# A change to a kernel

A Trainium2 kernel in raw Bass. Each change is traced through the code before it is run; then its result is given, and at the end why.

## The inputs

From the reference program:

~~~python
kernel_name = 'mk_conv_seq_d2_conv_nchw512_39b11b'
~~~

The reference program's inputs, by name, type and shape:

~~~text
x: float32 [8, 512, 32, 32]
L0_conv_norm_w: float32 [512]
L0_conv_norm_b: float32 [512]
L0_conv_qkv_w: float32 [1536, 512]
L0_conv_qkv_b: float32 [1536]
L0_conv_proj_w: float32 [512, 512]
L0_conv_proj_b: float32 [512]
L1_conv_gn_gamma: float32 [512]
L1_conv_gn_beta: float32 [512]
L1_conv_q_w: float32 [512, 512]
L1_conv_q_b: float32 [512]
L1_conv_k_w: float32 [512, 512]
L1_conv_k_b: float32 [512]
L1_conv_v_w: float32 [512, 512]
L1_conv_v_b: float32 [512]
L1_conv_proj_w: float32 [512, 512]
L1_conv_proj_b: float32 [512]
~~~

## The kernel

This version passes the check below. Parts that the changes do not touch are left out, as marked.

~~~python
from contextlib import ExitStack
import numpy as np
import concourse.bass as bass
from concourse import mybir
F32 = mybir.dt.float32
F16 = mybir.dt.float16
ALU = mybir.AluOpType
ACT = mybir.ActivationFunctionType
AX = mybir.AxisListType
ABSMAX = bass.bass_isa.ReduceOp.max
P = 128
B, C, T = 8, 512, 1024
CT = C // P
TT = T // P
HALF = 512
HEADS = 8
CH = C // HEADS
PAIRS = HEADS // 2
GROUP = C // 32
EPS0, EPS1 = 1e-5, 1e-6
WSC = 512.0
ZSC = 64.0
QSC = 1.0 / (WSC * ZSC * 2)
PSC = 4096.0
UNITS_PAIR = 2 * TT
UNITS0 = PAIRS * UNITS_PAIR
UNITS = UNITS0 + TT
QUARTERS = TT // 2
PV_PAIR = QUARTERS
PV0 = PAIRS * PV_PAIR
PVS = PV0 + 2 * QUARTERS
FILL = 6
G_PROJ0 = (PAIRS - 1) * FILL
G_PROJ1 = G_PROJ0 + CT
G_G = G_PROJ1 + CT
G_U = G_G + 2 * CT
G_NEXT = G_U + TT
GROUPS = G_NEXT + FILL
SPLITS = GROUPS - 2 * CT
STACK_INC = 4 * 16
V_INC = W_INC = 2 * 16
LAG0 = 3
PV_LAG = UNITS_PAIR // QUARTERS + LAG0
STEPS0 = UNITS_PAIR + PV_LAG + 1
AHEAD = 7
SLOTS = 4
def spread_chunks(first_step, per_step):
    steps, n = {}, 0
    for st, k in enumerate(per_step, first_step):
        steps[st] = [divmod(n + i, 4) for i in range(k)]
        n += k
    return steps
FILL_CHUNKS = spread_chunks(AHEAD, (2,) * 8 + (2, 2, 1, 1, 1, 1))
PROJ_CHUNKS = spread_chunks(17, (2, 2, 2, 2, 2, 3, 3))
NEXT_CHUNKS = spread_chunks(4, (4,) * FILL)
NEXT_AHEAD = {9: (0, 1), 10: (2,), 11: (3, 4, 5, 6)}
STEPS1 = TT + 4
def finished(chunks, st):
    return [j for j, i in chunks.get(st, ()) if i == 3]
def group_count(b, m):
    return b * GROUPS + (FILL + m + 1)
def split_count(b, m):
    return b * SPLITS + (FILL + (m if m < G_PROJ0 else m - 2 * CT) + 1)
def unit_count(b, n):
    return b * UNITS + (n + 1)
def staged_pv(b, v):
    return b * PVS + (v + 2)
def used_pv(b, v):
    return b * PVS + (v + 3)
def pair_unit(u):
    return (u % 4) // 2, 2 * (u // 4) + u % 2
def build(nc, x, w, y, consts, scratch, scratch_b):
    ctx = ExitStack()
    with ctx:
        def sb(name, cols, dt=F32):
            return ctx.enter_context(nc.sbuf_tensor(name, [P, cols], dt))
        def sem(name):
            return ctx.enter_context(nc.semaphore(name))
        def f16(ap):
            return ap.bitcast(F16)
        xin = sb("xin", CT * T)
        r2 = sb("x1_att", 2 * CT * T)
        r1 = sb("probs_t", 8192)
# ... lines 84 to 92 left out
        wm1 = sb("wm1", 2 * CT * C, F16)
        wu1 = sb("wu1", 2 * CT * C, F16)
# ... lines 95 to 97 left out
        small = sb("small", 160)
        xin_v = xin[:, :].rearrange("p (c t) -> p c t", c=CT)
# ... lines 100 to 119 left out
        wp0_v = wp0[:, :].rearrange("p (s c o) -> p s c o", s=2, c=CT)
        wm1_v = wm1[:, :].rearrange("p (s c o) -> p s c o", s=2, c=CT)
        wu1_v = wu1[:, :].rearrange("p (s c o) -> p s c o", s=2, c=CT)
        ident = cst[:, 0:P]
        gavg = cst[:, P:2 * P]
        w0t = r2[:, 0:6144].rearrange("p (c o) -> p c o", c=CT)
        wp0t = r2[:, 6144:8192].rearrange("p (c o) -> p c o", c=CT)
        wq1, wk1, wv1 = (r3[:, 2048 * i:2048 * i + 2048].rearrange("p (j c) -> p j c", j=CT) for i in range(3))
        m_raw = z0buf[:, 0:2048].rearrange("p (c o) -> p c o", c=CT)
        u_raw = z0buf[:, 2048:4096].rearrange("p (c o) -> p c o", c=CT)
        wp1t = globuf[:, :].rearrange("p (c o) -> p c o", c=CT)
        gain_row = stgbuf[:, 0:C]
        w0s = [f16(r1[:, 3072 * s:3072 * s + 3072]).rearrange("p (c n j o) -> p c n j o", c=CT, n=3, j=PAIRS)
               for s in range(2)]
        gain0, shift0 = vec[:, 0:4], vec[:, 4:8]
        bqkv, bp0_in = vec[:, 8:20], vec[:, 20:24]
        gain1, shift1 = vec[:, 24:28], vec[:, 28:32]
        bq1, bv1, bp1_in = vec[:, 32:36], vec[:, 36:40], vec[:, 40:44]
        b_qkv = small[:, 0:12]
        b_g = small[:, 12:16]
        b_out1 = small[:, 16:20]
        b_out0 = small[:, 20:24]
        tops = small[:, 24:28]
        inv = small[:, 28:32]
        exp_scale = small[:, 32:34]
        out_scale = small[:, 34:36]
        b_qk = small[:, 36:44].rearrange("p (n j) -> p n j", n=2)
        tmp = small[:, 52:76]
# ... lines 148 to 157 left out
        scores = ctx.enter_context(nc.psum_tensor("scores", [P, 2, 2, HALF], F32))
        trans = ctx.enter_context(nc.psum_tensor("transposed", [P, 2, T], F16))
        pv = ctx.enter_context(nc.psum_tensor("pv", [P, HALF], F32))
        proj = ctx.enter_context(nc.psum_tensor("proj", [P, HALF], F32))
        loaded0, loaded1, loadedv = sem("loaded0"), sem("loaded1"), sem("loadedv")
        bank_filled, bank_read = sem("bank_filled"), sem("bank_read")
        bias_sums, bias0_ready, bias_proj = sem("bias_sums"), sem("bias0_ready"), sem("bias_proj")
        tops_in, tops_out = sem("tops_in"), sem("tops_out")
        setup_chain = sem("setup_chain")
        w0_split, w0_stored = sem("w0_split"), sem("w0_stored")
        pvs_full, pvs_used = sem("pvs_full"), sem("pvs_used")
        with nc.Block() as block:
            @block.sync
            def _(sp):
                for dst, name in ((wq1, "q1"), (wk1, "k1"), (wv1, "v1"), (wp1t, "p1_t")):
                    sp.dma_start(dst, w[name].rearrange("(j p) c -> p j c", p=P)).then_inc(loaded1, 16)
                sp.dma_start(vec[:, 0:44], w["vectors"]).then_inc(loadedv, 16)
                sp.dma_start(cst[:, :], consts).then_inc(loadedv, 16)
                sp.dma_start(gain_row, w["gain1"].rearrange("(a n) -> a n", a=1).broadcast_to([P, C])).then_inc(loadedv, 16)
                for dst, name in ((w0t, "qkv_t"), (wp0t, "p0_t")):
                    sp.dma_start(dst, w[name].rearrange("(j p) c -> p j c", p=P)).then_inc(loaded0, 16)
                sp.wait_ge(w0_split, 1)
                for s in range(2):
                    for p in range(PAIRS + 1):
                        sp.dma_start(scratch[p, :, s * 1536:s * 1536 + 1536].rearrange("p (c n o) -> p c n o", c=CT, n=3),
                                     w0s[s][:, :, :, p % PAIRS, :]).then_inc(w0_stored, 16)
                for p in range(PAIRS + 1):
                    sp.dma_start(scratch_b[p], b_qk[:, :, p % PAIRS], allow_slow_non_contiguous=True).then_inc(w0_stored, 16)
                sp.wait_ge(w0_stored, 3 * (PAIRS + 1) * 16)
            @block.gpsimd
            def _(pool):
                nc.gpsimd.memset(neg_half, -0.5).then_inc(pvs_used, 2)
                pool.wait_ge(tops_in, 1)
                nc.gpsimd.partition_all_reduce(tops, tmp[:, 0:4], P, ABSMAX).then_inc(tops_out, 1)
            @block.tensor
            def _(pe):
                banks = [scores[:, k // 2, k % 2, :] for k in range(4)]
                fill = 0
                pe.wait_ge(loaded1, 4 * 16)
                for a_nat, b_v in ((wq1, wk1), (wv1, wp1t)):
                    for c in range(CT):
                        if fill >= 4:
                            pe.wait_ge(bank_read, fill - 3)
                        for k in range(CT):
                            last = nc.tensor.matmul(banks[fill % 4], a_nat[:, k, c * P:c * P + P], b_v[:, k, :],
                                                    start=(k == 0), stop=(k == CT - 1))
                        last.then_inc(bank_filled, 1)
                        fill += 1
                pe.wait_ge(loadedv, 3 * 16)
                pe.wait_ge(loaded0, 2 * 16)
                pe.wait_ge(bank_read, 2 * CT)
                for o in range(12):
                    for c in range(CT):
                        nc.tensor.matmul(proj[:, o:o + 1], w0t[:, c, o * P:o * P + P], shift0[:, c:c + 1],
                                         start=(c == 0), stop=(c == CT - 1))
                for o in range(CT):
                    cols = slice(o * P, o * P + P)
                    for k, (a, v) in enumerate([(m_raw, shift1), (wk1, bq1)]):
                        for c in range(CT):
                            nc.tensor.matmul(proj[:, 12 + o:13 + o], a[:, c, cols], v[:, c:c + 1],
                                             start=(k + c == 0), stop=(k == 1 and c == CT - 1))
                for o in range(CT):
                    cols = slice(o * P, o * P + P)
                    for k, (a, v) in enumerate([(u_raw, shift1), (wp1t, bv1)]):
                        for c in range(CT):
                            last = nc.tensor.matmul(proj[:, 16 + o:17 + o], a[:, c, cols], v[:, c:c + 1],
                                                    start=(k + c == 0), stop=(k == 1 and c == CT - 1))
                last.then_inc(bias_sums, 1)
                pe.wait_ge(bias0_ready, 1)
                for o in range(CT):
                    for c in range(CT):
                        last = nc.tensor.matmul(pv[:, o:o + 1], wp0t[:, c, o * P:o * P + P], b_qkv[:, 8 + c:9 + c],
                                                start=(c == 0), stop=(c == CT - 1))
                last.then_inc(bias_proj, 1)
            @block.scalar
            def _(act):
                banks = [scores[:, k // 2, k % 2, :] for k in range(4)]
                for n, d in enumerate([raw[:, c, :] for raw in (m_raw, u_raw) for c in range(CT)]):
                    act.wait_ge(bank_filled, n + 1)
                    nc.scalar.activation(d, banks[n % 4], ACT.Copy).then_inc(bank_read, 1)
                act.wait_ge(loadedv, 3 * 16)
                nc.scalar.activation(ident16[:, :], ident, ACT.Copy).then_inc(pvs_full, 1)
            @block.vector
            def _(dve):
                chain = 0
                def step(ins):
                    nonlocal chain
                    chain += 1
                    ins.then_inc(setup_chain, 1)
                    dve.wait_ge(setup_chain, chain)
                v = nc.vector
                dve.wait_ge(loadedv, 3 * 16)
                dve.wait_ge(bias_sums, 1)
                v.tensor_tensor(b_qkv, proj[:, 0:12], bqkv, ALU.add).then_inc(bias0_ready, 1)
                dve.wait_ge(bias0_ready, 1)
                step(v.tensor_tensor(b_g, proj[:, 12:16], gain1, ALU.mult))
                step(v.tensor_tensor(b_out1, proj[:, 16:20], bp1_in, ALU.add))
                for c in range(CT):
                    step(v.tensor_scalar(m_raw[:, c, :], m_raw[:, c, :], gain1[:, c:c + 1], None, ALU.mult))
                    step(v.tensor_tensor(m_raw[:, c, :], m_raw[:, c, :], gain_row, ALU.mult))
                    step(v.tensor_scalar(u_raw[:, c, :], u_raw[:, c, :], gain1[:, c:c + 1], None, ALU.mult))
                for c in range(CT):
                    step(v.tensor_reduce(tmp[:, 8 + c:9 + c], w0t[:, c, :], AX.X, ALU.max, apply_absolute_value=True))
                step(v.tensor_tensor(tmp[:, 8:12], tmp[:, 8:12], gain0, ALU.mult))
                step(v.tensor_reduce(tmp[:, 0:1], tmp[:, 8:12], AX.X, ALU.max, apply_absolute_value=True))
                step(v.tensor_reduce(tmp[:, 4:5], b_qkv, AX.X, ALU.max, apply_absolute_value=True))
                step(v.tensor_reduce(tmp[:, 1:2], wp0t, AX.XY, ALU.max, apply_absolute_value=True))
                step(v.tensor_reduce(tmp[:, 2:3], m_raw, AX.XY, ALU.max, apply_absolute_value=True))
                step(v.tensor_reduce(tmp[:, 5:6], b_g, AX.X, ALU.max, apply_absolute_value=True))
                step(v.tensor_reduce(tmp[:, 3:4], u_raw, AX.XY, ALU.max, apply_absolute_value=True))
                step(v.tensor_tensor(tmp[:, 0:1], tmp[:, 0:1], tmp[:, 4:5], ALU.max))
                v.tensor_tensor(tmp[:, 2:3], tmp[:, 2:3], tmp[:, 5:6], ALU.max).then_inc(tops_in, 1)
                dve.wait_ge(tops_out, 1)
                step(v.tensor_scalar(tops, tops, 1e-30, None, ALU.max))
                step(v.reciprocal(inv, tops))
                step(v.tensor_scalar(tmp[:, 0:4], inv, 0.5, None, ALU.mult))
                step(v.tensor_scalar(small[:, 36:44], b_qkv[:, 0:8], tmp[:, 0:1], None, ALU.mult))
                step(v.tensor_scalar(b_g, b_g, tmp[:, 2:3], None, ALU.mult))
                dve.wait_ge(bias_proj, 1)
                step(v.tensor_tensor(b_out0, pv[:, 0:4], bp0_in, ALU.add))
                step(v.tensor_tensor(tmp[:, 4:5], tops[:, 0:1], tops[:, 0:1], ALU.mult))
                step(v.tensor_scalar(exp_scale[:, 0:1], tmp[:, 4:5], 4.0 / CH ** 0.5, None, ALU.mult))
                step(v.tensor_scalar(exp_scale[:, 1:2], tops[:, 2:3], 2.0 / (ZSC * C ** 0.5), None, ALU.mult))
                step(v.tensor_tensor(tmp[:, 5:6], tops[:, 0:1], tops[:, 1:2], ALU.mult))
                step(v.tensor_scalar(out_scale[:, 0:1], tmp[:, 5:6], 2.0 / WSC, None, ALU.mult))
                step(v.tensor_scalar(out_scale[:, 1:2], tops[:, 3:4], 2.0 / PSC, None, ALU.mult))
                step(v.tensor_scalar(inv, inv, WSC, None, ALU.mult))
                step(v.tensor_scalar(tmp[:, 0:4], gain0, inv[:, 0:1], None, ALU.mult))
                for c in range(CT):
                    step(v.tensor_scalar(w0t[:, c, :], w0t[:, c, :], tmp[:, c:c + 1], None, ALU.mult))
                step(v.tensor_copy(w0s[0].rearrange("p c n j o -> p (c n j o)"), w0t.rearrange("p c o -> p (c o)")))
                v.tensor_tensor(w0s[1].rearrange("p c n j o -> p (c n j o)"), w0t.rearrange("p c o -> p (c o)"),
                                w0s[0].rearrange("p c n j o -> p (c n j o)"), ALU.subtract).then_inc(w0_split, 1)
                for k, (raw, pair) in enumerate(((wp0t, wp0_v), (m_raw, wm1_v), (u_raw, wu1_v))):
                    step(v.tensor_scalar(raw, raw, inv[:, k + 1:k + 2], None, ALU.mult))
                    step(v.tensor_copy(pair[:, 0], raw))
                    step(v.tensor_tensor(pair[:, 1], raw, pair[:, 0], ALU.subtract))
        x_loaded, y_stored = sem("x_loaded"), sem("y_stored")
        w_loaded = sem("w_loaded")
        stack_a, stack_b, v_moved = sem("stack_a"), sem("stack_b"), sem("v_moved")
        scores_done, neg_max_done, bias_done = sem("scores_done"), sem("neg_max_done"), sem("bias_done")
# ... lines 299 to 308 left out
        GN_CHAIN = 10
        def per_batch(eng, body):
            with eng.Fori(0, B - 1) as b:
                body(b, False)
            body(B - 1, True)
        def per_pair(eng, b, body):
            with eng.Fori(0, PAIRS - 1) as p:
                body(p, False)
            body(PAIRS - 1, True)
        def probs_t_of(u, s):
            head, tile = pair_unit(u)
            return probs_t[:, (u // 4) % 2, head, s, :, (tile % 2) * P:(tile % 2) * P + P]
        def free_within(v0):
            def free(u):
                return v0 + u // 4 - 1 if u % 4 == 0 and u >= 8 else None
            return free
        def free_across(v0):
            return lambda u: v0 - 1 if u == 0 else None
        def free_next_batch(v0):
            return lambda u: v0 if u == 2 else v0 - 2 if u == 0 else None
        def free1(v0, u):
            return v0 + 2 * (u // 2 - 1) if u % 2 == 0 and u >= 4 else None
        def free_nothing(u):
            return None
        def back(u):
            return SLOTS
        def back_first(u):
            return SLOTS if u >= SLOTS else None
        def back_next_batch(u):
            return 2 if u < 2 else SLOTS
        with nc.Block() as block:
            @block.sync
            def _(sp):
                def stacks_of(head, done):
                    rows = slice(head * CH, head * CH + CH)
                    low, high = slice(0, CH), slice(CH, P)
                    for dst, src in ((stacks[low, 1:3, head], qk_nat[rows, 1, :, :]),
                                     (stacks[high, 1:3, head], qk_nat[rows, 1, :, :]),
                                     (stacks[low, 0, head], qk_nat[rows, 0, 0, :]),
                                     (stacks[high, 0, head], qk_nat[rows, 0, 1, :])):
                        sp.dma_start(dst, src).then_inc(done, 16)
                def move_v(*halves):
                    for s in halves:
                        sp.dma_start(v_cur[:, s], v_nat[:, s]).then_inc(v_moved, 16)
                def load_x(b):
                    sp.dma_start(xin_v, x[b].rearrange("(c p) t -> p c t", p=P)).then_inc(x_loaded, 16)
                def load_w(p):
                    sp.dma_start(f16(wcurbuf[:, 0:1536]), scratch[p]).then_inc(w_loaded, 16)
                    sp.dma_start(b_cur, scratch_b[p]).then_inc(w_loaded, 16)
                load_x(0)
                load_w(0)
                sp.wait_ge(stg_used, 4)
                stacks_of(0, stack_a)
# ... lines 362 to 365 left out
                def batch(b, last):
                    def pair(p, last_pair):
                        bp = b * UNITS + p * UNITS_PAIR
                        if not last_pair:
# ... lines 370 to 383 left out
                    for q in range(QUARTERS):
# ... lines 385 to 391 left out
                        sp.dma_start(y[b].rearrange("(c p) t -> p c t", p=P)[:, :, cols], x1[:, :, cols])\
                          .then_inc(y_stored, 16)
                    if not last:
                        sp.wait_ge(stg_used, group_count(b, G_NEXT + 5))
                        load_w(1)
                        move_v(0)
                    sp.wait_ge(y_stored, (b * QUARTERS + QUARTERS) * 16)
                    if not last:
                        move_v(1)
                per_batch(sp, batch)
            @block.tensor
            def _(pe):
                THREE = ((0, 0), (0, 1), (1, 0))
                def products(out, terms, first, last):
                    for i, (lhs, rhs) in enumerate(terms):
                        for k, (a, c) in enumerate(THREE):
                            mm = nc.tensor.matmul(out, lhs(a), rhs(c), start=(first and i + k == 0),
                                                  stop=(last and i == len(terms) - 1 and k == 2))
                    return mm
                def group(out, terms):
                    return products(out, terms, True, True)
                def qkv_chunk(j, i):
                    if j < 4:
                        n, cols = (1, 0)[j // 2], slice((j % 2) * HALF, (j % 2) * HALF + HALF)
                        return products(proj[:, :], [(lambda s: w_cur[:, s, i, n, :], lambda s: z0[:, s, i, cols])],
                                        i == 0, i == 3)
                    rows = slice((4 * (j - 4) + i) * P, (4 * (j - 4) + i) * P + P)
                    return group(proj[:, i * P:i * P + P],
                                 [(lambda s, c=c: z0[:, s, c, rows], lambda s, c=c: w_cur[:, s, c, 2, :])
                                  for c in range(CT)])
                def qkv_chunks(chunks, count):
                    for j, i in chunks:
                        if i == 0:
                            pe.wait_ge(stg_full, count + j)
                        mm = qkv_chunk(j, i)
                        if i == 3:
                            mm.then_inc(group_done, 1)
                def transpose(n, slot, s, first=False):
                    ready, done, kept = ((hi_done, trans_hi, kept_hi), (lo_done, trans_lo, kept_lo))[s]
                    src = (probs_hi, probs_lo)[s]
                    if not first:
                        pe.wait_ge(kept, n - 1)
                    pe.wait_ge(ready, n)
                    for j in range(TT):
                        last = nc.tensor.transpose(trans[:, s, j * P:j * P + P], src[slot][:, j * P:j * P + P],
                                                   ident16[:, :])
                    last.then_inc(done, 1)
                def scores0(n0, st, moved, prologue=False):
                    head, tile = pair_unit(st)
# ... lines 441 to 451 left out
                def unit_step(n0, st, moved, prologue=False, between=lambda: None):
                    if st < UNITS_PAIR:
                        scores0(n0, st, moved, prologue)
                    u = st - LAG0
                    if 0 <= u < UNITS_PAIR:
                        transpose(n0 + (u + 1), u % SLOTS, 0, first=prologue and u == 0)
                    between()
                    if 0 <= u < UNITS_PAIR:
                        transpose(n0 + (u + 1), u % SLOTS, 1, first=prologue and u == 0)
                def gn_sums(n):
                    for k in range(2):
                        pe.wait_ge(gn_in, 2 * n + (k + 1))
                        nc.tensor.matmul(proj[:, k * CT:k * CT + CT], gavg,
                                         gn[:, 0, :] if k == 0 else gn[:, 3, :],
                                         start=True, stop=True).then_inc(gn_out, 1)
                gn_sums(0)
                pe.wait_ge(z_done0, CT)
# ... lines 469 to 479 left out
                def batch(b, last):
                    def pair(p, last_pair):
                        n0 = b * UNITS + p * UNITS_PAIR
                        v0 = b * PVS + p * PV_PAIR
                        m0 = b * GROUPS + p * FILL + FILL
                        moved = b * PAIRS + p + 1
                        def pv_chunk(st):
                            for q in range(QUARTERS):
                                j = st - (4 * q + PV_LAG)
                                if 0 <= j < 4:
# ... lines 490 to 503 left out
                                    if j == 3:
                                        mm.then_inc(pv_done, 1)
                        def fill(st):
                            pv_chunk(st)
                            if not last_pair:
# ... lines 509 to 527 left out
                    def out_proj_chunk(o, half, bank, i):
                        cols = slice(half * HALF, half * HALF + HALF)
                        return products(bank[:, :], [(lambda s: wp0_v[:, s, i, o * P:o * P + P],
                                                      lambda s: att[:, s, i, cols])], i == 0, i == 3)
# ... lines 532 to 606 left out
            @block.scalar
            def _(act):
                def exponentials(n, par, slot, layer, back):
                    act.wait_ge(bias_done, n)
                    if back is not None:
                        act.wait_ge(lo_done, n - back)
                    nc.scalar.activation(probs32[slot], scores[:, par, :, :].rearrange("p a t -> p (a t)"), ACT.Exp,
                                         bias=exp_bias[:, par:par + 1], scale=exp_scale[:, layer:layer + 1],
                                         accum_out=row_sum[:, par:par + 1]).then_inc(exp_done, 1)
                def rescale(n, par, slot):
                    act.wait_ge(inv_done, n)
                    nc.scalar.activation(probs32[slot], probs32[slot], ACT.Copy, scale=row_inv[:, par:par + 1])\
                      .then_inc(rescaled, 1)
                def keep_lo(n, dst, free):
                    act.wait_ge(trans_lo, n)
                    if free is not None:
                        act.wait_ge(pv_done, free)
                    nc.scalar.activation(dst, trans[:, 1, :].rearrange("p (j t) -> p j t", j=TT), ACT.Copy)\
                      .then_inc(kept_lo, 1)
                def unit_step(n0, st, free, back, between=lambda: None):
                    u = st - 1
                    if 0 <= u < UNITS_PAIR and u % 2 == 0:
                        rescale(n0 + (u + 1), 0, u % SLOTS)
                    if st < UNITS_PAIR:
                        exponentials(n0 + (st + 1), st % 2, st % SLOTS, 0, back(st))
                    between()
                    u = st - LAG0
                    if 0 <= u < UNITS_PAIR:
                        keep_lo(n0 + (u + 1), probs_t_of(u, 1), free(u))
                def stage(count, m, src, scale, bias, two_back=True):
                    act.wait_ge(group_done, count)
                    if two_back:
                        act.wait_ge(stg_used, count - 2)
                    if bias is None:
                        nc.scalar.activation(stg[:, m % 2, :], src, ACT.Copy, scale=scale).then_inc(stg_full, 1)
                    else:
                        nc.scalar.activation(stg[:, m % 2, :], src, ACT.Identity, scale=scale, bias=bias)\
                          .then_inc(stg_full, 1)
                def qkv_stage(count, j, two_back=True):
                    n = (1, 0)[j // 2] if j < 4 else None
                    bias = None if n is None else b_cur[:, n:n + 1]
                    stage(count, j, proj[:, :], QSC, bias, two_back)
                def normalise(src, count, first=False):
                    act.wait_ge(z_coef, count)
                    for half in range(2):
                        for c in range(CT):
                            if half == 1:
                                act.wait_ge(z_done0, (count - 1) * CT + (c + 1))
                            elif not first:
                                act.wait_ge(z_done1, (count - 2) * CT + (c + 1))
                            nc.scalar.activation(zst[:, c, :], src[:, c, half * HALF:half * HALF + HALF], ACT.Identity,
                                                 scale=gn[:, 8, c:c + 1], bias=gn[:, 9, c:c + 1]).then_inc(z32_done, 1)
                act.wait_ge(x_loaded, 16)
                normalise(xin_v, 1, first=True)
                for j in range(FILL):
# ... lines 662 to 664 left out
                def batch(b, last):
                    def pair(p, last_pair):
                        n0 = b * UNITS + p * UNITS_PAIR
                        v0 = b * PVS + p * PV_PAIR
                        m0 = b * GROUPS + p * FILL + FILL
                        def others(st):
                            for q in range(QUARTERS):
                                if st == 4 * q + PV_LAG + 3:
                                    act.wait_ge(pv_done, v0 + (q + 1))
                                    act.wait_ge(pvs_used, v0 + (q + 1))
                                    nc.scalar.activation(pvs[:, q % 2, 0:256], pv[:, 0:256], ACT.Copy, scale=1.0 / PSC)\
# ... lines 676 to 737 left out
                def row_max(n, par, layer):
                    dve.wait_ge(scores_done, n)
                    v.tensor_reduce(neg_max[:, par:par + 1], scores[:, par, :, :], AX.XY, ALU.max, negate=True)\
                     .then_inc(neg_max_done, 1)
                    dve.wait_ge(neg_max_done, n)
                    v.tensor_scalar(exp_bias[:, par:par + 1], neg_max[:, par:par + 1], exp_scale[:, layer:layer + 1],
                                    None, ALU.mult).then_inc(bias_done, 1)
                def row_inverse(n, par):
                    dve.wait_ge(exp_done, n)
                    v.tensor_scalar(row_scaled[:, par:par + 1], row_sum[:, par:par + 1], 1.0 / PSC, None, ALU.mult)\
                     .then_inc(sum_scaled, 1)
                    dve.wait_ge(sum_scaled, n)
                    v.reciprocal(row_inv[:, par:par + 1], row_scaled[:, par:par + 1]).then_inc(inv_done, 1)
                def split(n, h, par, slot, back):
                    if par == 1:
                        dve.wait_ge(inv_done, n)
                        v.tensor_scalar(probs32[slot], probs32[slot], row_inv[:, par:par + 1], None, ALU.mult)\
                         .then_inc(rescaled_odd, 1)
                        dve.wait_ge(rescaled_odd, h)
                    else:
                        dve.wait_ge(rescaled, h)
                    if back is not None:
                        dve.wait_ge(trans_hi, n - back)
                    v.tensor_copy(probs_hi[slot], probs32[slot]).then_inc(hi_done, 1)
                def keep_hi(n, dst, free):
                    dve.wait_ge(trans_hi, n)
                    if free is not None:
                        dve.wait_ge(pv_done, free)
                    v.tensor_copy(dst, trans[:, 0, :].rearrange("p (j t) -> p j t", j=TT)).then_inc(kept_hi, 1)
                def unit_step(n0, h0, st, free, back):
                    if 0 <= st - 1 < UNITS_PAIR:
                        row_inverse(n0 + st, (st - 1) % 2)
                    if st < UNITS_PAIR:
                        row_max(n0 + (st + 1), st % 2, 0)
                    if 0 <= st - 1 < UNITS_PAIR:
                        split(n0 + st, h0 + ((st - 1) // 2 + 1), (st - 1) % 2, (st - 1) % SLOTS, back(st - 1))
                    u = st - LAG0
                    if 0 <= u < UNITS_PAIR:
                        keep_hi(n0 + (u + 1), probs_t_of(u, 0), free(u))
                def group_hi(dst, m, count):
                    dve.wait_ge(stg_full, count)
                    v.tensor_copy(dst, stg[:, m % 2, :]).then_inc(stg_hi, 1)
                def qkv_hi(j, count):
                    if j < 4:
                        cols = slice((j % 2) * HALF, (j % 2) * HALF + HALF)
                        group_hi(qk_nat[:, (1, 0)[j // 2], 0, cols], j, count)
                    else:
                        group_hi(v_nat[:, 0, 4 * (j - 4):4 * (j - 4) + 4, :].rearrange("p j c -> p (j c)"), j, count)
                def stats(src, c, half):
                    v.bn_stats(gn_stats[:, c * 12 + half * 6:c * 12 + half * 6 + 6],
                               src[:, c, half * HALF:half * HALF + HALF]).then_inc(gn_chain, 1)
# ... lines 789 to 791 left out
                    def step(ins):
                        done[0] += 1
                        ins.then_inc(gn_chain, 1)
                        dve.wait_ge(gn_chain, base + done[0])
# ... lines 796 to 819 left out
                def norm_split(dst, k):
                    for half in range(2):
                        cols = slice(half * HALF, half * HALF + HALF)
                        for c in range(CT):
                            n = k * 2 * CT + (half * CT + c + 1)
                            dve.wait_ge(z32_done, n)
                            v.tensor_copy(dst[:, 0, c, cols], zst[:, c, :]).then_inc(z_hi, 1)
                            if half == 0:
                                dve.wait_ge(z_hi, n)
                                v.tensor_tensor(dst[:, 1, c, cols], zst[:, c, :], dst[:, 0, c, cols], ALU.subtract)\
                                 .then_inc(z_done0, 1)
                def all_stats(src):
                    for c in range(CT):
                        for half in range(2):
                            stats(src, c, half)
# ... lines 835 to 904 left out
                def group_lo(lo, hi, m, count):
                    pool.wait_ge(stg_hi, count)
                    g.tensor_tensor(lo, stg[:, m % 2, :], hi, ALU.subtract).then_inc(stg_used, 1)
                def qkv_lo(j, count):
                    if j < 4:
                        n, cols = (1, 0)[j // 2], slice((j % 2) * HALF, (j % 2) * HALF + HALF)
                        group_lo(qk_nat[:, n, 1, cols], qk_nat[:, n, 0, cols], j, count)
                    else:
                        rows = slice(4 * (j - 4), 4 * (j - 4) + 4)
                        group_lo(v_nat[:, 1, rows, :].rearrange("p j c -> p (j c)"),
                                 v_nat[:, 0, rows, :].rearrange("p j c -> p (j c)"), j, count)
                def residual0(b, m, c, half):
                    pool.wait_ge(stg_full, group_count(b, m))
                    cols = slice(half * HALF, half * HALF + HALF)
                    g.tensor_tensor(x1[:, c, cols], stg[:, m % 2, :], xin_v[:, c, cols], ALU.add).then_inc(stg_used, 1)
                def rough_rsqrt(k):
                    pool.wait_ge(pow_in, k + 1)
                    g.tensor_tensor(gn[:, 5, :], gn[:, 4, :], neg_half, ALU.pow).then_inc(pow_out, 1)
                def split_lo(n, slot, back):
                    pool.wait_ge(hi_done, n)
                    if back is not None:
                        pool.wait_ge(trans_lo, n - back)
                    g.tensor_tensor(probs_lo[slot], probs32[slot], probs_hi[slot], ALU.subtract).then_inc(lo_done, 1)
                def unit_step(n0, st, back):
                    if 0 <= st - 1 < UNITS_PAIR:
                        split_lo(n0 + st, (st - 1) % SLOTS, back(st - 1))
                def norm_lo(dst, k):
                    for c in range(CT):
                        pool.wait_ge(z_hi, k * 2 * CT + (CT + c + 1))
                        g.tensor_tensor(dst[:, 1, c, HALF:T], zst[:, c, :], dst[:, 0, c, HALF:T], ALU.subtract)\
                         .then_inc(z_done1, 1)
# ... lines 936 to 996 left out
_VECTORS = ("L0_conv_norm_w", "L0_conv_norm_b", "L0_conv_qkv_b", "L0_conv_proj_b", "L1_conv_gn_gamma",
            "L1_conv_gn_beta", "L1_conv_q_b", "L1_conv_v_b", "L1_conv_proj_b")
def kernel(**inputs):
# ... lines 1000 to 1004 left out
    def by_kind(a):
        a = np.asarray(a)
        return a.reshape(HEADS, 3, CH, -1).swapaxes(0, 1).reshape(a.shape)
# ... lines 1008 to 1022 left out
    ap = {k: nc.dram_tensor(k, list(a.shape), F32, kind="ExternalInput").ap() for k, a in arrays.items()}
    y = nc.dram_tensor("y", [B, C, T], F32, kind="ExternalOutput").ap()
    scratch = nc.dram_tensor("w_pairs", [PAIRS + 1, P, 2 * CT * 3 * P], F16).ap()
    scratch_b = nc.dram_tensor("b_pairs", [PAIRS + 1, P, 2], F32).ap()
# ... lines 1027 to 1030 left out
~~~

## The check

Each version is built for the chip and then run in the instruction-level simulator with its race detector on. The run must end, and the outputs must be finite and agree with the reference within bounds. A version can fail by a data race, a semaphore race, a deadlock, NaN or inf, wrong values, a read of memory that it has not written, or a refusal by the build. The simulator fills memory that was never written with NaN and refuses most reads of bytes that still belong to an earlier tile.

## Change 1, to the kernel above

~~~diff
--- before.py
+++ after.py
@@ -131,6 +131,8 @@
         gain_row = stgbuf[:, 0:C]
         w0s = [f16(r1[:, 3072 * s:3072 * s + 3072]).rearrange("p (c n j o) -> p c n j o", c=CT, n=3, j=PAIRS)
                for s in range(2)]
+        wp0_scaled = r1[:, 6144:8192].rearrange("p (c o) -> p c o", c=CT)
+        m_gained, u_gained = (wide[:, :].bitcast(F32).rearrange("p (c o) -> p c o", c=CT) for wide in (wm1, wu1))
         gain0, shift0 = vec[:, 0:4], vec[:, 4:8]
         bqkv, bp0_in = vec[:, 8:20], vec[:, 20:24]
         gain1, shift1 = vec[:, 24:28], vec[:, 28:32]
@@ -159,24 +161,34 @@
         trans = ctx.enter_context(nc.psum_tensor("transposed", [P, 2, T], F16))
         pv = ctx.enter_context(nc.psum_tensor("pv", [P, HALF], F32))
         proj = ctx.enter_context(nc.psum_tensor("proj", [P, HALF], F32))
-        loaded0, loaded1, loadedv = sem("loaded0"), sem("loaded1"), sem("loadedv")
+        loaded_qk, loaded_vp, loadedv = sem("loaded_qk"), sem("loaded_vp"), sem("loadedv")
+        loaded_w0, loaded_wp0 = sem("loaded_w0"), sem("loaded_wp0")
         bank_filled, bank_read = sem("bank_filled"), sem("bank_read")
-        bias_sums, bias0_ready, bias_proj = sem("bias_sums"), sem("bias0_ready"), sem("bias_proj")
+        bias_sums0, bias_sums1, bias0_ready, bias_proj = (sem("bias_sums0"), sem("bias_sums1"), sem("bias0_ready"),
+                                                          sem("bias_proj"))
+        factor0_ready, factor1_ready = sem("factor0_ready"), sem("factor1_ready")
+        w_scaled, hi_for_pool, lo_by_pool = sem("w_scaled"), sem("hi_for_pool"), sem("lo_by_pool")
         tops_in, tops_out = sem("tops_in"), sem("tops_out")
         setup_chain = sem("setup_chain")
         w0_split, w0_stored = sem("w0_split"), sem("w0_stored")
+        x_loaded = sem("x_loaded")
         pvs_full, pvs_used = sem("pvs_full"), sem("pvs_used")
         with nc.Block() as block:
             @block.sync
             def _(sp):
-                for dst, name in ((wq1, "q1"), (wk1, "k1"), (wv1, "v1"), (wp1t, "p1_t")):
-                    sp.dma_start(dst, w[name].rearrange("(j p) c -> p j c", p=P)).then_inc(loaded1, 16)
+                def load_weights(dst, name, done):
+                    sp.dma_start(dst, w[name].rearrange("(j p) c -> p j c", p=P)).then_inc(done, 16)
+                load_weights(wq1, "q1", loaded_qk)
+                load_weights(wk1, "k1", loaded_qk)
                 sp.dma_start(vec[:, 0:44], w["vectors"]).then_inc(loadedv, 16)
                 sp.dma_start(cst[:, :], consts).then_inc(loadedv, 16)
                 sp.dma_start(gain_row, w["gain1"].rearrange("(a n) -> a n", a=1).broadcast_to([P, C])).then_inc(loadedv, 16)
-                for dst, name in ((w0t, "qkv_t"), (wp0t, "p0_t")):
-                    sp.dma_start(dst, w[name].rearrange("(j p) c -> p j c", p=P)).then_inc(loaded0, 16)
-                sp.wait_ge(w0_split, 1)
+                load_weights(w0t, "qkv_t", loaded_w0)
+                load_weights(wv1, "v1", loaded_vp)
+                load_weights(wp1t, "p1_t", loaded_vp)
+                load_weights(wp0t, "p0_t", loaded_wp0)
+                sp.dma_start(xin_v, x[0].rearrange("(c p) t -> p c t", p=P)).then_inc(x_loaded, 16)
+                sp.wait_ge(w0_split, CT)
                 for s in range(2):
                     for p in range(PAIRS + 1):
                         sp.dma_start(scratch[p, :, s * 1536:s * 1536 + 1536].rearrange("p (c n o) -> p c n o", c=CT, n=3),
@@ -188,41 +200,45 @@
             def _(pool):
                 nc.gpsimd.memset(neg_half, -0.5).then_inc(pvs_used, 2)
                 pool.wait_ge(tops_in, 1)
-                nc.gpsimd.partition_all_reduce(tops, tmp[:, 0:4], P, ABSMAX).then_inc(tops_out, 1)
+                nc.gpsimd.partition_all_reduce(tops[:, 0:2], tmp[:, 0:2], P, ABSMAX).then_inc(tops_out, 1)
+                pool.wait_ge(hi_for_pool, 1)
+                nc.gpsimd.tensor_tensor(wp0_v[:, 1], wp0_scaled, wp0_v[:, 0], ALU.subtract).then_inc(lo_by_pool, 1)
+                pool.wait_ge(tops_in, 2)
+                nc.gpsimd.partition_all_reduce(tops[:, 2:4], tmp[:, 2:4], P, ABSMAX).then_inc(tops_out, 1)
+                pool.wait_ge(hi_for_pool, 2)
+                nc.gpsimd.tensor_tensor(wu1_v[:, 1], u_raw, wu1_v[:, 0], ALU.subtract).then_inc(lo_by_pool, 1)
             @block.tensor
             def _(pe):
                 banks = [scores[:, k // 2, k % 2, :] for k in range(4)]
-                fill = 0
-                pe.wait_ge(loaded1, 4 * 16)
-                for a_nat, b_v in ((wq1, wk1), (wv1, wp1t)):
-                    for c in range(CT):
-                        if fill >= 4:
-                            pe.wait_ge(bank_read, fill - 3)
+                def product(a_nat, b_v, fills):
+                    for c, fill in enumerate(fills):
+                        if fill >= CT:
+                            pe.wait_ge(bank_read, fill - CT + 1)
                         for k in range(CT):
-                            last = nc.tensor.matmul(banks[fill % 4], a_nat[:, k, c * P:c * P + P], b_v[:, k, :],
+                            last = nc.tensor.matmul(banks[fill % CT], a_nat[:, k, c * P:c * P + P], b_v[:, k, :],
                                                     start=(k == 0), stop=(k == CT - 1))
                         last.then_inc(bank_filled, 1)
-                        fill += 1
+                def vector_sums(col, pairs):
+                    for o in range(CT):
+                        for k, (a, v) in enumerate(pairs):
+                            for c in range(CT):
+                                last = nc.tensor.matmul(proj[:, col + o:col + o + 1], a[:, c, o * P:o * P + P],
+                                                        v[:, c:c + 1], start=(k + c == 0),
+                                                        stop=(k == len(pairs) - 1 and c == CT - 1))
+                    return last
+                pe.wait_ge(loaded_qk, 2 * 16)
+                product(wq1, wk1, range(CT))
                 pe.wait_ge(loadedv, 3 * 16)
-                pe.wait_ge(loaded0, 2 * 16)
+                pe.wait_ge(loaded_w0, 16)
+                for n in range(3):
+                    last = vector_sums(CT * n, [(w0t[:, :, n * C:n * C + C], shift0)])
+                last.then_inc(bias_sums0, 1)
+                pe.wait_ge(loaded_vp, 2 * 16)
+                product(wv1, wp1t, range(CT, 2 * CT))
                 pe.wait_ge(bank_read, 2 * CT)
-                for o in range(12):
-                    for c in range(CT):
-                        nc.tensor.matmul(proj[:, o:o + 1], w0t[:, c, o * P:o * P + P], shift0[:, c:c + 1],
-                                         start=(c == 0), stop=(c == CT - 1))
-                for o in range(CT):
-                    cols = slice(o * P, o * P + P)
-                    for k, (a, v) in enumerate([(m_raw, shift1), (wk1, bq1)]):
-                        for c in range(CT):
-                            nc.tensor.matmul(proj[:, 12 + o:13 + o], a[:, c, cols], v[:, c:c + 1],
-                                             start=(k + c == 0), stop=(k == 1 and c == CT - 1))
-                for o in range(CT):
-                    cols = slice(o * P, o * P + P)
-                    for k, (a, v) in enumerate([(u_raw, shift1), (wp1t, bv1)]):
-                        for c in range(CT):
-                            last = nc.tensor.matmul(proj[:, 16 + o:17 + o], a[:, c, cols], v[:, c:c + 1],
-                                                    start=(k + c == 0), stop=(k == 1 and c == CT - 1))
-                last.then_inc(bias_sums, 1)
+                vector_sums(12, [(m_raw, shift1), (wk1, bq1)])
+                vector_sums(16, [(u_raw, shift1), (wp1t, bv1)]).then_inc(bias_sums1, 1)
+                pe.wait_ge(loaded_wp0, 16)
                 pe.wait_ge(bias0_ready, 1)
                 for o in range(CT):
                     for c in range(CT):
@@ -232,11 +248,22 @@
             @block.scalar
             def _(act):
                 banks = [scores[:, k // 2, k % 2, :] for k in range(4)]
-                for n, d in enumerate([raw[:, c, :] for raw in (m_raw, u_raw) for c in range(CT)]):
-                    act.wait_ge(bank_filled, n + 1)
-                    nc.scalar.activation(d, banks[n % 4], ACT.Copy).then_inc(bank_read, 1)
+                def keep_product(raw, fills):
+                    for c, fill in enumerate(fills):
+                        act.wait_ge(bank_filled, fill + 1)
+                        nc.scalar.activation(raw[:, c, :], banks[fill % CT], ACT.Copy).then_inc(bank_read, 1)
+                keep_product(m_raw, range(CT))
                 act.wait_ge(loadedv, 3 * 16)
                 nc.scalar.activation(ident16[:, :], ident, ACT.Copy).then_inc(pvs_full, 1)
+                act.wait_ge(factor0_ready, 1)
+                for c in range(CT):
+                    nc.scalar.activation(w0t[:, c, :], w0t[:, c, :], ACT.Copy, scale=tmp[:, 12 + c:13 + c]).then_inc(w_scaled, 1)
+                keep_product(u_raw, range(CT, 2 * CT))
+                nc.scalar.activation(wp0_scaled, wp0t, ACT.Copy, scale=inv[:, 1:2]).then_inc(w_scaled, 1)
+                act.wait_ge(factor1_ready, 1)
+                nc.scalar.activation(u_raw, u_gained, ACT.Copy, scale=inv[:, 3:4]).then_inc(w_scaled, 1)
+                for c in range(CT):
+                    nc.scalar.activation(m_raw[:, c, :], m_gained[:, c, :], ACT.Copy, scale=inv[:, 2:3]).then_inc(w_scaled, 1)
             @block.vector
             def _(dve):
                 chain = 0
@@ -246,53 +273,69 @@
                     ins.then_inc(setup_chain, 1)
                     dve.wait_ge(setup_chain, chain)
                 v = nc.vector
+                def top(dst, src, axes):
+                    step(v.tensor_reduce(dst, src, axes, ALU.max, apply_absolute_value=True))
                 dve.wait_ge(loadedv, 3 * 16)
-                dve.wait_ge(bias_sums, 1)
+                dve.wait_ge(loaded_w0, 16)
+                for c in range(CT):
+                    top(tmp[:, 8 + c:9 + c], w0t[:, c, :], AX.X)
+                step(v.tensor_tensor(tmp[:, 8:12], tmp[:, 8:12], gain0, ALU.mult))
+                top(tmp[:, 0:1], tmp[:, 8:12], AX.X)
+                dve.wait_ge(loaded_wp0, 16)
+                top(tmp[:, 1:2], wp0t, AX.XY)
+                dve.wait_ge(bias_sums0, 1)
                 v.tensor_tensor(b_qkv, proj[:, 0:12], bqkv, ALU.add).then_inc(bias0_ready, 1)
                 dve.wait_ge(bias0_ready, 1)
+                top(tmp[:, 4:5], b_qkv, AX.X)
+                v.tensor_tensor(tmp[:, 0:1], tmp[:, 0:1], tmp[:, 4:5], ALU.max).then_inc(tops_in, 1)
+                dve.wait_ge(tops_out, 1)
+                step(v.tensor_scalar(tops[:, 0:2], tops[:, 0:2], 1e-30, None, ALU.max))
+                step(v.reciprocal(tmp[:, 4:6], tops[:, 0:2]))
+                step(v.tensor_scalar(inv[:, 0:2], tmp[:, 4:6], WSC, None, ALU.mult))
+                v.tensor_scalar(tmp[:, 12:16], gain0, inv[:, 0:1], None, ALU.mult).then_inc(factor0_ready, 1)
+                step(v.tensor_scalar(tmp[:, 16:17], tmp[:, 4:5], 0.5, None, ALU.mult))
+                step(v.tensor_scalar(small[:, 36:44], b_qkv[:, 0:8], tmp[:, 16:17], None, ALU.mult))
+                step(v.tensor_tensor(tmp[:, 6:8], tops[:, 0:2], tops[:, 0:1].broadcast_to([P, 2]), ALU.mult))
+                step(v.tensor_scalar(exp_scale[:, 0:1], tmp[:, 6:7], 4.0 / CH ** 0.5, None, ALU.mult))
+                step(v.tensor_scalar(out_scale[:, 0:1], tmp[:, 7:8], 2.0 / WSC, None, ALU.mult))
+                for c in range(CT):
+                    hi, lo = (w0s[k][:, c].rearrange("p n j o -> p (n j o)") for k in range(2))
+                    dve.wait_ge(w_scaled, c + 1)
+                    step(v.tensor_copy(hi, w0t[:, c, :]))
+                    v.tensor_tensor(lo, w0t[:, c, :], hi, ALU.subtract).then_inc(w0_split, 1)
+                for c in range(CT):
+                    dve.wait_ge(bank_read, c + 1)
+                    step(v.scalar_tensor_tensor(m_gained[:, c, :], m_raw[:, c, :], gain1[:, c:c + 1], gain_row,
+                                                ALU.mult, ALU.mult))
+                top(tmp[:, 2:3], m_gained, AX.XY)
+                for c in range(CT):
+                    dve.wait_ge(bank_read, CT + c + 1)
+                    step(v.tensor_scalar(u_gained[:, c, :], u_raw[:, c, :], gain1[:, c:c + 1], None, ALU.mult))
+                top(tmp[:, 3:4], u_gained, AX.XY)
+                dve.wait_ge(w_scaled, CT + 1)
+                v.tensor_copy(wp0_v[:, 0], wp0_scaled).then_inc(hi_for_pool, 1)
+                dve.wait_ge(bias_sums1, 1)
                 step(v.tensor_tensor(b_g, proj[:, 12:16], gain1, ALU.mult))
                 step(v.tensor_tensor(b_out1, proj[:, 16:20], bp1_in, ALU.add))
+                top(tmp[:, 5:6], b_g, AX.X)
+                v.tensor_tensor(tmp[:, 2:3], tmp[:, 2:3], tmp[:, 5:6], ALU.max).then_inc(tops_in, 1)
+                dve.wait_ge(tops_out, 2)
+                step(v.tensor_scalar(tops[:, 2:4], tops[:, 2:4], 1e-30, None, ALU.max))
+                step(v.reciprocal(tmp[:, 4:6], tops[:, 2:4]))
+                v.tensor_scalar(inv[:, 2:4], tmp[:, 4:6], WSC, None, ALU.mult).then_inc(factor1_ready, 1)
+                step(v.tensor_scalar(tmp[:, 17:18], tmp[:, 4:5], 0.5, None, ALU.mult))
+                step(v.tensor_scalar(b_g, b_g, tmp[:, 17:18], None, ALU.mult))
+                step(v.tensor_scalar(exp_scale[:, 1:2], tops[:, 2:3], 2.0 / (ZSC * C ** 0.5), None, ALU.mult))
+                step(v.tensor_scalar(out_scale[:, 1:2], tops[:, 3:4], 2.0 / PSC, None, ALU.mult))
+                dve.wait_ge(w_scaled, CT + 2)
+                v.tensor_copy(wu1_v[:, 0], u_raw).then_inc(hi_for_pool, 1)
                 for c in range(CT):
-                    step(v.tensor_scalar(m_raw[:, c, :], m_raw[:, c, :], gain1[:, c:c + 1], None, ALU.mult))
-                    step(v.tensor_tensor(m_raw[:, c, :], m_raw[:, c, :], gain_row, ALU.mult))
-                    step(v.tensor_scalar(u_raw[:, c, :], u_raw[:, c, :], gain1[:, c:c + 1], None, ALU.mult))
-                for c in range(CT):
-                    step(v.tensor_reduce(tmp[:, 8 + c:9 + c], w0t[:, c, :], AX.X, ALU.max, apply_absolute_value=True))
-                step(v.tensor_tensor(tmp[:, 8:12], tmp[:, 8:12], gain0, ALU.mult))
-                step(v.tensor_reduce(tmp[:, 0:1], tmp[:, 8:12], AX.X, ALU.max, apply_absolute_value=True))
-                step(v.tensor_reduce(tmp[:, 4:5], b_qkv, AX.X, ALU.max, apply_absolute_value=True))
-                step(v.tensor_reduce(tmp[:, 1:2], wp0t, AX.XY, ALU.max, apply_absolute_value=True))
-                step(v.tensor_reduce(tmp[:, 2:3], m_raw, AX.XY, ALU.max, apply_absolute_value=True))
-                step(v.tensor_reduce(tmp[:, 5:6], b_g, AX.X, ALU.max, apply_absolute_value=True))
-                step(v.tensor_reduce(tmp[:, 3:4], u_raw, AX.XY, ALU.max, apply_absolute_value=True))
-                step(v.tensor_tensor(tmp[:, 0:1], tmp[:, 0:1], tmp[:, 4:5], ALU.max))
-                v.tensor_tensor(tmp[:, 2:3], tmp[:, 2:3], tmp[:, 5:6], ALU.max).then_inc(tops_in, 1)
-                dve.wait_ge(tops_out, 1)
-                step(v.tensor_scalar(tops, tops, 1e-30, None, ALU.max))
-                step(v.reciprocal(inv, tops))
-                step(v.tensor_scalar(tmp[:, 0:4], inv, 0.5, None, ALU.mult))
-                step(v.tensor_scalar(small[:, 36:44], b_qkv[:, 0:8], tmp[:, 0:1], None, ALU.mult))
-                step(v.tensor_scalar(b_g, b_g, tmp[:, 2:3], None, ALU.mult))
+                    dve.wait_ge(w_scaled, CT + 3 + c)
+                    step(v.tensor_copy(wm1_v[:, 0, c], m_raw[:, c, :]))
+                    step(v.tensor_tensor(wm1_v[:, 1, c], m_raw[:, c, :], wm1_v[:, 0, c], ALU.subtract))
                 dve.wait_ge(bias_proj, 1)
-                step(v.tensor_tensor(b_out0, pv[:, 0:4], bp0_in, ALU.add))
-                step(v.tensor_tensor(tmp[:, 4:5], tops[:, 0:1], tops[:, 0:1], ALU.mult))
-                step(v.tensor_scalar(exp_scale[:, 0:1], tmp[:, 4:5], 4.0 / CH ** 0.5, None, ALU.mult))
-                step(v.tensor_scalar(exp_scale[:, 1:2], tops[:, 2:3], 2.0 / (ZSC * C ** 0.5), None, ALU.mult))
-                step(v.tensor_tensor(tmp[:, 5:6], tops[:, 0:1], tops[:, 1:2], ALU.mult))
-                step(v.tensor_scalar(out_scale[:, 0:1], tmp[:, 5:6], 2.0 / WSC, None, ALU.mult))
-                step(v.tensor_scalar(out_scale[:, 1:2], tops[:, 3:4], 2.0 / PSC, None, ALU.mult))
-                step(v.tensor_scalar(inv, inv, WSC, None, ALU.mult))
-                step(v.tensor_scalar(tmp[:, 0:4], gain0, inv[:, 0:1], None, ALU.mult))
-                for c in range(CT):
-                    step(v.tensor_scalar(w0t[:, c, :], w0t[:, c, :], tmp[:, c:c + 1], None, ALU.mult))
-                step(v.tensor_copy(w0s[0].rearrange("p c n j o -> p (c n j o)"), w0t.rearrange("p c o -> p (c o)")))
-                v.tensor_tensor(w0s[1].rearrange("p c n j o -> p (c n j o)"), w0t.rearrange("p c o -> p (c o)"),
-                                w0s[0].rearrange("p c n j o -> p (c n j o)"), ALU.subtract).then_inc(w0_split, 1)
-                for k, (raw, pair) in enumerate(((wp0t, wp0_v), (m_raw, wm1_v), (u_raw, wu1_v))):
-                    step(v.tensor_scalar(raw, raw, inv[:, k + 1:k + 2], None, ALU.mult))
-                    step(v.tensor_copy(pair[:, 0], raw))
-                    step(v.tensor_tensor(pair[:, 1], raw, pair[:, 0], ALU.subtract))
-        x_loaded, y_stored = sem("x_loaded"), sem("y_stored")
+                v.tensor_tensor(b_out0, pv[:, 0:4], bp0_in, ALU.add)
+        y_stored = sem("y_stored")
         w_loaded = sem("w_loaded")
         stack_a, stack_b, v_moved = sem("stack_a"), sem("stack_b"), sem("v_moved")
         scores_done, neg_max_done, bias_done = sem("scores_done"), sem("neg_max_done"), sem("bias_done")
@@ -355,7 +398,6 @@
                 def load_w(p):
                     sp.dma_start(f16(wcurbuf[:, 0:1536]), scratch[p]).then_inc(w_loaded, 16)
                     sp.dma_start(b_cur, scratch_b[p]).then_inc(w_loaded, 16)
-                load_x(0)
                 load_w(0)
                 sp.wait_ge(stg_used, 4)
                 stacks_of(0, stack_a)
~~~

### Trace

**Step 1. The hunks in order.**
- Hunk 1 adds `wp0_scaled` on `r1[:, 6144:8192]`, and fp32 views `m_gained`, `u_gained` over `wm1`, `wu1`.
- Hunk 2, semaphores: the load counts are divided, and `bias_sums0/1`, `factor0/1_ready`, `w_scaled`, `hi_for_pool`, `lo_by_pool` are added. `x_loaded` moves up.
- Hunk 2, sync: loads are reordered, x[0] is loaded here, and `w0_split` is awaited at `CT`.
- Hunk 3, Pool: two all-reduces on halves of `tops`, and two low-part subtractions into `wp0_v[:, 1]` and `wu1_v[:, 1]`.
- Hunk 3, PE: product 1, sums in `proj` 0:12, product 2, sums in `proj` 12:20, then `pv`.
- Hunk 4, ACT: keeps the products and scales w0t, wp0t, u, m.
- Hunk 5, DVE: a new order of maxima, factors and splits.
- Hunk 6 removes `load_x(0)` from the second block.

**Step 2. Views.** `w0s` covers r1 fp32 columns 0:6144, so `wp0_scaled` is disjoint from it. `wm1` holds 2·4·512 = 4096 fp16, which is 8192 bytes per partition, or 2048 fp32. That gives `m_gained` the shape [P,4,512]. The sizes agree. `small[:, 52:76]` gives `tmp` 24 columns, and the highest used is 17.

**Step 3. Can the PE and ACT block each other?** Product 1 has fills 0..3 and takes no `bank_read` wait. `bias_sums0` follows. DVE can then raise `tops_in` to 1, Pool answers with `tops_out` 1, and `factor0_ready` follows. ACT leaves its wait, scales w0t and reads fills 4..7. Product 2's waits are `bank_read` 1..4, all supplied by `keep_product(m_raw, range(CT))`. No cycle appears.

**Step 4. The `proj` bank.** Do PE writes to columns 12:20 meet DVE's read of 0:12? The PE first passes `pe.wait_ge(bank_read, 2 * CT)`. Count 8 needs ACT's second `keep_product`, which sits behind `factor0_ready`, itself issued after DVE waited for `bias0_ready`. The read is therefore over. The Trainium skill's PSUM page asks for guarding by bank and quadrant, and this chain does so. DVE's read of 12:20 waits for `bias_sums1`, after which the PE writes only `pv`.

**Step 5. w0t and its split.** ACT scales w0t in place. Its former readers are the PE, covered by `bias_sums0`, and DVE's maxima, each in a `step`. `w_scaled` reaches 1..4, and DVE waits `c + 1`. `hi` completes through `step` before `lo` reads it. The sync engine needs `w0_split` 4, and `b_qk` was written in a `step` earlier. This part is ordered.

**Step 6. Scalars.** `inv[:, 0:2]` completes before `factor0_ready` is issued. `tmp[:, 4:5]` holds 1/top0, so 0.5 times it matches the old factor. `tmp[:, 6:8]` holds top0² and top0·top1, feeding `exp_scale` and `out_scale` with the old constants. The values are preserved.

**Step 7. Pool.** Pool waits in the order `tops_in` 1, `hi_for_pool` 1, `tops_in` 2, `hi_for_pool` 2, and DVE produces them in that order. At `hi_for_pool` 1, `wp0_scaled` is complete through `w_scaled` 5 (`CT + 1`). Both all-reduces read finished columns: `tmp` 0:2 at count 1, and 2:4 at count 2. The operands lie in SBUF, so Pool's lack of PSUM access does not matter.

**Step 8. In-place reuse of u_raw and m_raw.** ACT overwrites both after `factor1_ready`. The PE's reads end at `bias_sums1`, which DVE awaited before that increment. DVE's own reads were steps. These write-after-read pairs hold.

**Step 9. u over wu1.** `u_gained` and `wu1_v` share bytes. One ACT instruction reads all of `u_gained` and raises `w_scaled` to 6. DVE waits `CT + 2` = 6 before `v.tensor_copy(wu1_v[:, 0], u_raw)`, and Pool's write comes later still. Whole buffer read, then overwritten: closed.

**Step 10. Does m over wm1 have the same cover?** Here ACT works by chunk: `nc.scalar.activation(m_raw[:, c, :], m_gained[:, c, :], ...)`, raising `w_scaled` to 7, 8, 9, 10 for c = 0..3. DVE waits `CT + 3 + c`, which is 7, 8, 9, 10. Bytes per partition:
- `m_gained[:, c]` is 2048c to 2048c+2048.
- `wm1_v[:, 0, c]` is 1024c to 1024c+1024.
- `wm1_v[:, 1, c]` is 4096+1024c to 4096+1024c+1024, since `"p (s c o)"` puts s outermost.

Trip c = 0, wait 7: the high part writes 0:1024, inside chunk 0, already read. The low part writes 4096:5120, inside `m_gained[:, 2]` (4096:6144). ACT has read that chunk only at `w_scaled` 9.

Trip c = 1, wait 8: the low part writes 5120:6144, again chunk 2, needing 9.

Trip c = 2, wait 9: high 2048:3072 is in chunk 1, read. Low 6144:7168 is in chunk 3, which needs 10.

Trip c = 3, wait 10: everything has been read.

**Step 11. Does any other line order these?** ACT has no wait between its four m activations, and DVE has none on ACT beyond `w_scaled`. The intervening `setup_chain` waits concern DVE alone. The engines have separate instruction streams ordered only by semaphores, as the Trainium skill's architecture page states. Timing may let ACT get ahead during the u copy, but no count proves it. Fp16 remainders could replace fp32 weights under ACT's read.

**Step 12. Remaining places.** x[0] now lands in `xin_v`, a separately allocated buffer, and `x_loaded` still reaches 16 for ACT's wait. The final `b_out0` add has no increment before the block ends, and its inputs are ordered by `bias_proj`. `lo_by_pool` has no printed waiter, and the printed setup code has no later consumer inside the block. Most of lines 84 to 119 are left out, so other aliases are not judged.

**Step 13. Weighing.** No deadlock, bad count or illegal operand was found ahead of the wm1 overlap. The forecast is a data race between DVE's write of `wm1_v[:, 1, 0]` and ACT's read of `m_gained[:, 2, :]`. Wrong values are possible only on an adverse timing, whereas the missing order exists on every schedule.

Verdict before the run: it fails with a data race (chance of passing: 5 in 100).

### Result

The version failed with a data race.

~~~text
RaceCondition: Single-core race (core 0)
WRITE(wm1) without proper synchronization with prior op READ(wm1) which is Activation instruction #18, but this WRITE is only synchronized with Activation instructions through #16.
Prior Instruction I-293 : ACT Activation out=[dt.float32@z0_set+1024:[[4096, 128], [1, 512]]] in=[dt.float32@wm1_set+1024:[[2048, 128], [1, 512]], 0, dt.float32@small_set+30:[[160, 128], [1, 1]], 0] func=ActivationFunctionType.Copy  update:S[w_scaled]++1
Current Instruction I-411 : DVE TensorTensor wait:S[setup_chain]>=40 out=[dt.float16@wm1_set+2048:[[4096, 128], [1, 512]]] in=[dt.float32@z0_set:[[4096, 128], [1, 512]], dt.float16@wm1_set:[[4096, 128], [1, 512]]] op=AluOpType.subtract  update:S[setup_chain]++1
~~~

## Trying a fix

Step 10 found it. DVE I-411, the low part for c = 0 at fp16 column 2048, meets ACT's read of `m_gained[:, 2]` in #18 (I-293), while `w_scaled` 7 covers #16 only. The repair must demand 9 for trips 0 and 1, and 10 for trips 2 and 3.

~~~diff
--- before.py
+++ after.py
@@ -331,5 +331,5 @@
                 v.tensor_copy(wu1_v[:, 0], u_raw).then_inc(hi_for_pool, 1)
                 for c in range(CT):
-                    dve.wait_ge(w_scaled, CT + 3 + c)
+                    dve.wait_ge(w_scaled, CT + 5 + c // 2)
                     step(v.tensor_copy(wm1_v[:, 0, c], m_raw[:, c, :]))
                     step(v.tensor_tensor(wm1_v[:, 1, c], m_raw[:, c, :], wm1_v[:, 0, c], ALU.subtract))
~~~

The waits become 9, 9, 10, 10, so each low part follows the read of the chunk it covers, and each high part and `m_raw` chunk stays ordered. ACT raises `w_scaled` to 10 without waiting for these DVE steps, so no cycle arises. The remaining risk is a hidden second fault: an alias in the left-out lines, or the final `b_out0` write that relies on the block end. Both seem less likely than a pass. Chance of passing: 86 in 100.

The patched version passed the check.

The pass confirms that the wait closes the reported race; the patched version was not run on a chip. It cures the fault and keeps the chunks. "must demand 9 for trips 0 and 1, and 10 for trips 2 and 3" holds for the low parts only: the high parts need 7, 8, 9 and 10. Keeping `CT + 3 + c` before `tensor_copy` and putting the patch's wait between it and `tensor_tensor` would keep the overlap given up in trips 0 and 2. The alias in the left-out lines that the try names as a risk is a guess, and the run reported none.

## Why change 1 failed

The deciding rule, from the Trainium skill's architecture page, is that engines run in parallel and synchronise only through semaphores. Before the change DVE scaled `m_raw` in place and split it in one chain of `step` calls, with no fp32 view over `wm1`.

The result on a chip could be wrong too: where DVE overtakes ACT, fp16 remainders replace unread fp32 weights. Whether the timing ever allows it was not tested.

The trace in hindsight. The forecast was right, by the true cause. Step 10 decided it: its c = 0 pair is the pair in the message, and its counts 7 to 10, recounted as four w0t scalings, one wp0t, one u and four m, hold. Step 12 left aliases on unprinted lines unjudged. The patched version keeps the unincremented `b_out0` add and the `wu1` overlay of step 9, so the pass settles that the checker accepts both.

To carry over. When a wide buffer is overlaid on its own narrower split result and the work is cut into chunks, compare the byte ranges of every output plane with each chunk still unread at that trip's semaphore count. Matching chunk indices do not imply matching bytes.
